# A change to a kernel

A Trainium2 kernel in Tile. Each change is traced through the code before it is run; then its result is given, and at the end why.

## The reference

~~~python
import numpy as np
import jax
import jax.numpy as jnp
def _softmax(x, axis=-1):
    return jax.nn.softmax(x, axis=axis)
def _gelu(x):
    return jax.nn.gelu(x, approximate=True)
def _silu(x):
    return jax.nn.silu(x)
def _sigmoid(x):
    return jax.nn.sigmoid(x)
def _layernorm(x, axis=-1, eps=1e-05):
    m = jnp.mean(x, axis=axis, keepdims=True)
    v = jnp.var(x, axis=axis, keepdims=True)
    return (x - m) / jnp.sqrt(v + eps)
def _scatter_add(tgt, idx, src, axis=0):
    return tgt.at[idx].add(src)
def _segment_sum(src, seg, n):
    return jax.ops.segment_sum(src, seg, n)
kernel_name = 'mk_gnn_preln_d1_gnn_r8_bad59f'
def setup_inputs(seed: int=0):
    np.random.seed(seed)
    _w = jnp.asarray
    def _rec_inputs():
        import jax
        import jax.numpy as jnp
        _gk = jax.random.key(seed)
        x = -0.0003713 + 1 * jax.random.normal(jax.random.fold_in(_gk, 1), (12500, 256), jnp.float32)
        src = jax.random.randint(jax.random.fold_in(_gk, 2), (200000,), 0, 12500, jnp.int32)
        dst = jnp.minimum((12500 * jax.random.uniform(jax.random.fold_in(_gk, 3), (200000,)) ** 2.0).astype(jnp.int32), 99999)
        _o = jnp.argsort(dst, stable=True)
        src = src[_o]
        dst = dst[_o]
        return (x, src, dst)
    x, src, dst = _rec_inputs()
    def _L0_gnn_setup():
        import jax, jax.numpy as jnp
        import numpy as np
        N, HID, HEADS = (6250, 256, 8)
        D = HID // HEADS
        E = 100000
        def _gnn_layer(x, edge_index, Wq, bq, Wk, bk, Wv, bv, Wskip, bskip, gamma, beta):
            n = x.shape[0]
            src, dst = (edge_index[0], edge_index[1])
            q = (x @ Wq + bq).reshape(n, HEADS, D)
            k = (x @ Wk + bk).reshape(n, HEADS, D)
            v = (x @ Wv + bv).reshape(n, HEADS, D)
            logits = jnp.einsum('ehd,ehd->eh', q[dst], k[src]) / jnp.sqrt(jnp.float32(D))
            seg_max = jax.ops.segment_max(logits, dst, num_segments=n)
            expv = jnp.exp(logits - seg_max[dst])
            denom = jax.ops.segment_sum(expv, dst, num_segments=n)
            attn = expv / denom[dst]
            agg = jax.ops.segment_sum(attn[:, :, None] * v[src], dst, num_segments=n)
            out = agg.reshape(n, HID) + (x @ Wskip + bskip)
            h = jax.nn.gelu(out, approximate=False)
            y = x + h
            mu = jnp.mean(y, axis=-1, keepdims=True)
            var = jnp.var(y, axis=-1, keepdims=True)
            return (y - mu) / jnp.sqrt(var + 1e-05) * gamma + beta
        key = jax.random.key(seed)
        ks = jax.random.split(key, 12)
        s = 0.02
        x = jax.random.normal(ks[0], (N, HID), dtype=jnp.float32)
        edge_index = jax.random.randint(ks[1], (2, E), 0, N, dtype=jnp.int64)
        Wq = jax.random.normal(ks[2], (HID, HID), dtype=jnp.float32) * s
        bq = jnp.zeros((HID,), dtype=jnp.float32)
        Wk = jax.random.normal(ks[3], (HID, HID), dtype=jnp.float32) * s
        bk = jnp.zeros((HID,), dtype=jnp.float32)
        Wv = jax.random.normal(ks[4], (HID, HID), dtype=jnp.float32) * s
        bv = jnp.zeros((HID,), dtype=jnp.float32)
        Wskip = jax.random.normal(ks[5], (HID, HID), dtype=jnp.float32) * s
        bskip = jnp.zeros((HID,), dtype=jnp.float32)
        gamma = jnp.ones((HID,), dtype=jnp.float32)
        beta = jnp.zeros((HID,), dtype=jnp.float32)
        return {'x': x, 'edge_index': edge_index, 'Wq': Wq, 'bq': bq, 'Wk': Wk, 'bk': bk, 'Wv': Wv, 'bv': bv, 'Wskip': Wskip, 'bskip': bskip, 'gamma': gamma, 'beta': beta}
    _L0_gnn_all = _L0_gnn_setup()
    _L0_gnn_in = {k: v for k, v in _L0_gnn_all.items() if k in ('Wq', 'bq', 'Wk', 'bk', 'Wv', 'bv', 'Wskip', 'bskip', 'gamma', 'beta')}
    del _L0_gnn_all
    return {'x': x, 'src': src, 'dst': dst, 'L0_gnn_Wq': _L0_gnn_in['Wq'], 'L0_gnn_bq': _L0_gnn_in['bq'], 'L0_gnn_Wk': _L0_gnn_in['Wk'], 'L0_gnn_bk': _L0_gnn_in['bk'], 'L0_gnn_Wv': _L0_gnn_in['Wv'], 'L0_gnn_bv': _L0_gnn_in['bv'], 'L0_gnn_Wskip': _L0_gnn_in['Wskip'], 'L0_gnn_bskip': _L0_gnn_in['bskip'], 'L0_gnn_gamma': _L0_gnn_in['gamma'], 'L0_gnn_beta': _L0_gnn_in['beta']}
def reference(x, src, dst, L0_gnn_Wq, L0_gnn_bq, L0_gnn_Wk, L0_gnn_bk, L0_gnn_Wv, L0_gnn_bv, L0_gnn_Wskip, L0_gnn_bskip, L0_gnn_gamma, L0_gnn_beta):
    import jax
    import jax.numpy as jnp
    def _L0_gnn_ref(x, edge_index, Wq, bq, Wk, bk, Wv, bv, Wskip, bskip, gamma, beta):
        import jax, jax.numpy as jnp
        import numpy as np
        N, HID, HEADS = (6250, 256, 8)
        D = HID // HEADS
        E = 100000
        def _gnn_layer(x, edge_index, Wq, bq, Wk, bk, Wv, bv, Wskip, bskip, gamma, beta):
            n = x.shape[0]
            src, dst = (edge_index[0], edge_index[1])
            q = (x @ Wq + bq).reshape(n, HEADS, D)
            k = (x @ Wk + bk).reshape(n, HEADS, D)
            v = (x @ Wv + bv).reshape(n, HEADS, D)
            logits = jnp.einsum('ehd,ehd->eh', q[dst], k[src]) / jnp.sqrt(jnp.float32(D))
            seg_max = jax.ops.segment_max(logits, dst, num_segments=n)
            expv = jnp.exp(logits - seg_max[dst])
            denom = jax.ops.segment_sum(expv, dst, num_segments=n)
            attn = expv / denom[dst]
            agg = jax.ops.segment_sum(attn[:, :, None] * v[src], dst, num_segments=n)
            out = agg.reshape(n, HID) + (x @ Wskip + bskip)
            h = jax.nn.gelu(out, approximate=False)
            y = x + h
            mu = jnp.mean(y, axis=-1, keepdims=True)
            var = jnp.var(y, axis=-1, keepdims=True)
            return (y - mu) / jnp.sqrt(var + 1e-05) * gamma + beta
        return _gnn_layer(x, edge_index, Wq, bq, Wk, bk, Wv, bv, Wskip, bskip, gamma, beta)
    edge_index = jnp.stack([src, dst])
    h = jnp.maximum(_layernorm(x, axis=-1), 0.0)
    x = x + _L0_gnn_ref(h, edge_index, L0_gnn_Wq, L0_gnn_bq, L0_gnn_Wk, L0_gnn_bk, L0_gnn_Wv, L0_gnn_bv, L0_gnn_Wskip, L0_gnn_bskip, L0_gnn_gamma, L0_gnn_beta)
    return x
~~~

## The kernel

This version passes the check below. Parts that the changes do not touch are left out, as marked.

~~~python
import math
from contextlib import ExitStack
import concourse.bass as bass
import concourse.tile as tile
from concourse import mybir
from concourse._compat import with_exitstack
from concourse.bass import ds
from concourse.masks import make_identity
F32 = mybir.dt.float32
F32R = mybir.dt.float32r
BF16 = mybir.dt.bfloat16
I32 = mybir.dt.int32
U8 = mybir.dt.uint8
AF = mybir.ActivationFunctionType
# ... lines 15 to 20 stand in the diff
P = 128
HEADS = 8
BIG = 1.0e38
OFF = 1 << 20
EPS = 1e-5
S = 8
K = 3
CH = K * P
WN = 64
# ... lines 30 to 34 left out
SURE = 50
PAD = 127.0
ROOM = 128
QT = 6
IN_RANGE = "every node's number in the tables made on the chip is clamped to the list of nodes"
@with_exitstack
def gnn_kernel(ctx: ExitStack, tc: tile.TileContext, x, src, dst, Wq, bq, Wk, bk, Wv, bv,
               Wskip, bskip, gamma, beta, out):
    nc = tc.nc
    N, HID = x.shape
    E = src.shape[0]
    D = HID // HEADS
    KC = HID // P
    SUMS = HEADS * (D + 1)
    KV = 2 * HID
    NBLK = N // P + 1
    NP = NBLK * P
    NB = next(n for n in (7, 6, 5, 4, 3, 2, 1) if NBLK % n == 0)
    assert HID % P == 0 and NP + P <= OFF and NBLK <= P and N > P
    dram = ctx.enter_context(tc.tile_pool(name="dram", bufs=1, space=DRAM))
    consts = ctx.enter_context(tc.tile_pool(name="consts", bufs=1))
# ... lines 56 to 60 left out
    w_s = consts.tile([P, KC, HID], F32, name="w_s")
# ... lines 62 to 70 left out
    def rows(t, a):
        return nc.scalar.dma_start(t, bass.AP(tensor=a.tensor, offset=a.offset,
                                              ap=[[0, t.shape[0]], [1, HID]]))
    def pieces(b3, b, scale):
        with tc.tile_pool(name="pcs", bufs=1) as pool:
            left = pool.tile([3, 3, HID], F32, name="left")
            t = pool.tile([3, 3, HID], BF16, name="piece")
            own = pool.tile([3, 2], F32, name="piece_of")
# ... lines 79 to 96 left out
    def transposed(pool, psum, h):
# ... lines 98 to 100 left out
        hT = pool.tile([P, KC, P], F32, name="hT")
# ... lines 102 to 112 left out
    def project():
        last, turned, products = None, None, []
# ... lines 115 to 121 left out
        with tc.tile_pool(name="proj_c", bufs=1) as cpool, \
                tc.tile_pool(name="proj", bufs=2) as pool, \
                tc.tile_pool(name="proj_ps", bufs=2, space=PSUM) as psum:
# ... lines 125 to 150 left out
            def prepare(g):
# ... lines 152 to 170 left out
                last = nc.vector.scalar_tensor_tensor(nr[:, :, 0], mv[:, :, 0], -1.0, nr[:, :, 1],
# ... lines 172 to 180 left out
            for g, (b0, n) in enumerate(zip(starts, sizes)):
# ... lines 182 to 199 left out
                for b in range(n):
                    hT, turned = transposed(pool, psum, h[:, b, :])
# ... lines 202 to 235 left out
    def finish(pool, psum, n, xt, sums, weights, h, b_s, bet, o):
# ... lines 237 to 242 left out
        for b in range(n):
            hT, _ = transposed(pool, psum, h[:, b, :])
# ... lines 245 to 262 left out
    NST = -(-(LEN + LEN // 128) // (CH - 1))
# ... lines 264 to 267 left out
    NT = NP + P
    NSLOT = (NBLK + S - 1) // 2 * 2
    assert NSLOT <= P
    pl = ctx.enter_context(tc.tile_pool(name="plan", bufs=1))
# ... lines 272 to 274 left out
    slot_row = pl.tile([1, NSLOT // 2, 4], I32, name="slot_row")
# ... lines 276 to 279 left out
    with tc.tile_pool(name="pln", bufs=1) as pool, tc.tile_pool(name="pln_e", bufs=1) as ep, \
            tc.tile_pool(name="pln_ps", bufs=1, space=PSUM) as psum:
# ... lines 282 to 290 left out
    with branch.Else():
# ... lines 292 to 295 left out
        with tc.tile_pool(name="gfin", bufs=2) as pool, \
                tc.tile_pool(name="gfin_c", bufs=1) as cpool, \
                tc.tile_pool(name="gfin_ps", bufs=2, space=PSUM) as psum:
# ... lines 299 to 302 left out
            for b0 in range(0, NBLK, NB):
                xt = pool.tile([P, NB, HID], F32, name="x_f")
                sums = pool.tile([P, NB, SUMS], F32, name="sums")
# ... lines 306 to 329 left out
def load_edges(nc, pool, a, E, C, fill, name):
    t = pool.tile([P, C], I32, name=name)
    full, rest = divmod(E, C)
# ... lines 333 to 346 left out
def make_plan(tc, pool, ep, psum, src, dst, N, LEN, NST, SLACK, NT, dram, ident, flag, idx, d0_row,
              slot_row, e_tab, pen_tab, products, bytes_x, bytes_row):
    nc = tc.nc
    E = src.shape[0]
    STEP = CH - 1
    C = -(-max(E, (S - 1) * LEN + SLACK + STEP * NST + 1) // P)
# ... lines 353 to 379 left out
    last = pool.tile([NST, S], F32, name="last")
# ... lines 381 to 391 left out
    step = pool.tile([NST, 1], F32, name="step")
    nc.gpsimd.iota(step, pattern=[[0, 1]], base=0, channel_multiplier=STEP,
                   allow_small_or_imprecise_dtypes=True)
# ... lines 395 to 427 left out
    turn = pool.tile([NST, S], F32, name="turn")
# ... lines 429 to 467 left out
    nc.vector.tensor_scalar(full, done, float(P), None, op0=OP.is_ge)
# ... lines 469 to 522 left out
    M = slot_row.shape[1] * 2
# ... lines 524 to 528 left out
    due = pool.tile([1, M], I32, name="due")
    nc.gpsimd.iota(due, pattern=[[1, M // 2], [0, 2]], base=0, channel_multiplier=0)
    nc.vector.tensor_scalar(due, due, FIN_RATE, None, op0=OP.mult)
    nc.vector.tensor_scalar(due, due, 5, None, op0=OP.arith_shift_right)
    late = pool.tile([1, 2, M], F32, name="late")
# ... lines 534 to 599 left out
def make_near(tc, near, near_n, late):
    nc = tc.nc
    with tc.tile_pool(name="near", bufs=1) as pool:
# ... lines 603 to 618 left out
        for out, count, first, w, twice, base in parts:
# ... lines 620 to 645 left out
            if base:
                ends = pool.tile([6 * S, 1], F32, name="near_e")
                nc.vector.tensor_sub(ends, pick[:, 3:4], pick[:, 5:6])
                nc.vector.tensor_scalar(out[:, ::w], grp[:, ::w], ends, None, op0=OP.mult)
def walk_streams(tc, N, HID, NST, KL, many, ident, idx, d0_row, slot_row, near, near_n, e_tab, pen_tab, h_tab,
                 kv_tab, q_pc, table, x, out, w_s, one_row, b_s3, b_o3, gam, eps):
    nc = tc.nc
    KV = kv_tab.shape[1]
    SUMS = HID + HEADS
    D = HID // HEADS
    SH = S * HEADS
    KC = HID // P
    NT = table.shape[1]
    NPAIR = slot_row.shape[1]
    tab = table.rearrange("s n d -> (s n) d")
    latest = {}
    def keep(ins):
        before = latest.get(ins.ins.engine)
        if before is not None:
            tc.add_manual_dep(ins.ins, before, mybir.DependencyInfo(
# ... lines 666 to 674 stand in the diff
        return a.rearrange("n d -> (n d)").bitcast(U8), 4 * d
    def at_byte(a, first, n, used):
        flat, size = a
        first = nc.s_assert_within(first, 0, flat.shape[0] - n * size,
                                   skip_runtime_bounds_check_because=IN_RANGE)
        return flat[ds(first, n * size)].rearrange("(n d) -> n d", d=size)[:, :4 * used]
    x_b, out_b, h_b, q_b, tab_b = (bytes_of(a) for a in (x, out, h_tab, q_pc, tab))
    row_b = [bytes_of(table[s]) for s in range(S)]
    BX, BR = 4 * HID, 4 * KV
    class Pair:
        own, depth = "", 2
        def __init__(self, pool, m, ps_h, ps_o, keep):
            self.pool, self.m, self.ps_h, self.ps_o, self.keep = pool, m, ps_h, ps_o, keep
        def places(self):
            self.sums = self.pool.tile([P, 2, SUMS], F32, name="sums")
# ... lines 690 to 692 left out
            self.g = self.sums.rearrange("p b d -> p (b d)")[:, :2 * HID].rearrange(
                "p (b d) -> p b d", b=2)
            self.y = self.o
        def fetch(self):
            self.places()
            rows = loaded(slot_row[0:1, self.m, 0:4], (S * NT - P) * BR)
            for b in range(2):
                self.rows_of(self.sums[:, b, :], tab_b, rows[2 + b], SUMS)
                self.rows_of(self.x[:, b, :], x_b, rows[b], HID)
                self.rows_of(self.h[:, b, :], h_b, rows[b], HID)
        def rows_of(self, t, tab, first, used):
            self.keep(nc.sync.dma_start(t.bitcast(U8), at_byte(tab, first, P, used)))
        def divisors(self):
            self.den = self.pool.tile([P, 2, HEADS], F32, name="den")
            self.keep(nc.vector.tensor_scalar(self.den, self.sums[:, :, :HEADS], 1e-30, None,
                                              op0=OP.max))
            self.keep(nc.vector.reciprocal(self.den, self.den))
        def turn(self):
            ps = self.ps_h()
            for b in range(2):
# ... lines 713 to 720 stand in the diff
                self.sums[:, :, HEADS:].rearrange("p b (h d) -> p b h d", h=HEADS),
                self.den[:, :, :, None].to_broadcast([P, 2, HEADS, D])))
        def skip(self):
            self.ps = self.ps_o()
            self.keep(nc.tensor.matmul(self.ps, one_row, b_s3, start=True, stop=False,
                                       skip_group_check=True))
            for b in range(2):
                for c in range(KC):
                    self.keep(nc.tensor.matmul(self.ps[:, b, :], self.hT[:, b, c, :], w_s[:, c, :],
                                               start=False, stop=False, skip_group_check=True))
        def add(self):
            for b in range(2):
                self.keep(nc.tensor.matmul(self.ps[:, b, :], ident, self.o[:, b, :], start=False,
                                           stop=True, skip_group_check=True))
        def gelu(self):
            self.keep(nc.scalar.activation(self.g, self.ps, AF.Gelu))
        def stats(self):
            self.keep(nc.vector.tensor_add(self.g, self.g, self.h))
            st = self.pool.tile([P, 2, 6], F32, name="st")
            self.mv = self.pool.tile([P, 2, 2], F32, name="mv" + self.own, bufs=self.depth)
            for b in range(2):
                self.keep(nc.vector.bn_stats(st[:, b, :], self.g[:, b, :]))
            for b in range(2):
                self.keep(nc.vector.bn_aggr(self.mv[:, b, :], st[:, b, :]))
        def root(self):
            self.rstd = self.pool.tile([P, 2], F32, name="rstd" + self.own, bufs=self.depth)
            self.keep(nc.scalar.activation(self.rstd, self.mv[:, :, 1], AF.Sqrt, bias=eps))
        def factors(self):
            self.nm = self.pool.tile([P, 2], F32, name="nm" + self.own, bufs=self.depth)
            self.keep(nc.vector.reciprocal(self.rstd, self.rstd))
            self.keep(nc.vector.scalar_tensor_tensor(self.nm, self.mv[:, :, 0], -1.0, self.rstd,
                                                     op0=OP.mult, op1=OP.mult))
        def normal(self):
            for b in range(2):
                self.keep(nc.scalar.activation(self.g[:, b, :], self.g[:, b, :], AF.Identity,
                                               scale=self.rstd[:, b:b + 1],
                                               bias=self.nm[:, b:b + 1]))
        def shifted(self):
            self.xb = hot_ps.tile([P, 2, HID], F32, name="ps_hot")
            self.keep(nc.tensor.matmul(self.xb, one_row, b_o3, start=True, stop=False,
                                       skip_group_check=True))
            for b in range(2):
                self.keep(nc.tensor.matmul(self.xb[:, b, :], ident, self.x[:, b, :], start=False,
                                           stop=True, skip_group_check=True))
        def scale(self):
            self.keep(nc.vector.tensor_mul(self.g, self.g,
                                           gam[:, None, :].to_broadcast([P, 2, HID])))
            self.keep(nc.vector.tensor_add(self.y, self.g, self.xb))
        def store(self, b):
            if b == 0 and not self.own:
# ... lines 771 to 781 stand in the diff
            self.x = room[:, 2 * SUMS:2 * SUMS + 2 * HID].rearrange("p (b d) -> p b d", b=2)
            self.h = room[:, 2 * SUMS + 2 * HID:2 * SUMS + 4 * HID].rearrange(
                "p (b d) -> p b d", b=2)
            self.o = self.g = self.sums[:, :, HEADS:]
            self.y = self.x
        def fetch_rows(self):
            self.places()
            rows = loaded(slot_row[0:1, self.m, 0:4], (S * NT - P) * BR)
            self.nodes, self.rows = rows[:2], rows[2:]
            for b, node in enumerate(self.nodes):
                self.rows_of(self.x[:, b, :], x_b, node, HID)
                self.rows_of(self.h[:, b, :], h_b, node, HID)
        def fetch_sums(self):
            for b, row in enumerate(self.rows):
                self.rows_of(self.sums[:, b, :], tab_b, row, SUMS)
    rest = []
    with ExitStack() as es:
        def pool_of(name, bufs, **kw):
            return es.enter_context(tc.tile_pool(name=name, bufs=bufs, **kw))
        one = pool_of("wk1", 1)
        gath = pool_of("gath", 1)
        early = pool_of("early", 3)
        hold = pool_of("hold", 2)
        hot = pool_of("hot", 2)
        work = pool_of("work", 2)
        fin = pool_of("fin", 2)
        qe_ps = pool_of("qe_ps", 2, space=PSUM)
        hot_ps = pool_of("hot_ps", 2, space=PSUM)
# ... lines 810 to 816 left out
        for i in range(2):
            t = one.tile([P, S, HEADS], F32, name=f"wden{i}")
            nc.vector.memset(t, 1.0)
            wden.append(t)
        def nodes(c):
            return loaded(d0_row[0:1, c * S:(c + 1) * S], (N - 1) * BR)
        dummy = one.tile([1, 2], F32, name="dummy")
        nc.vector.memset(dummy, 1.0)
        def table_of(function):
            keep(nc.scalar.activation(dummy[:, 1:2], dummy[:, 0:1], function))
        def tiles_of(c):
            return KL if c == NST - 1 else K
        rows = [[gath.tile([P, S, KV], F32, name=f"kv{i}{j}") for j in range(K)] for i in range(2)]
        ORDER = (1, 0, 2)
        turned = xt_ps.tile([P, CH + 2 * SH], F32, name="ps_x")
        step = [dict() for _ in range(NST + 3)]
# ... lines 833 to 863 left out
        def gather_next(c, j, part):
            if 0 <= c < NST - 2 and j < tiles_of(c + 2):
                gather(c + 2, j, range(2 * part, 2 * part + 2), latest[DVE] if part else None)
        def hot_e(c, i):
            if i == 0:
                step[c]["to_e"] = hot.tile([P, QT, CH], F32R, name="to_e")
            ps = hot_ps.tile([P, S * WN], F32, name="ps_hot")
# ... lines 871 to 874 left out
        def hot_n(c, j):
            n = near_n.shape[1]
            if j == 0:
                step[c]["to_n"] = hot.tile([P, K, n], F32, name="to_n", bufs=1)
            ps = hot_ps.tile([P, S * WN], F32, name="ps_hot")[:, :n]
            keep(nc.tensor.matmul(ps, step[c]["et"][:, j * P:(j + 1) * P], near_n, start=True,
                                  stop=True))
            keep(nc.scalar.activation(step[c]["to_n"][:, j, :], ps, AF.Relu, scale=-1.0,
                                      bias=ones))
        def spread(c, j, half):
            g = step[c]
            ps = qe_ps.tile([P, 2, 2, HID], F32, name="ps_qe")
            for a in range(2):
                for b in range(2):
                    i, at, w = rows_of(4 * half + 2 * a + b)
                    keep(nc.tensor.matmul(ps[:, b, a, :],
                                          g["to_e"][at:at + w, i, j * P:(j + 1) * P],
                                          g["qw"][at:at + w, i, :], start=True, stop=True))
            g["qe", half] = ps
        def times(c, j, half):
            g = step[c]
            k = g["kv"][j][:, 4 * half:4 * half + 4, :HID].rearrange("p (a b) d -> p a b d", a=2)
            keep(nc.vector.tensor_tensor(k, g["qe", half].rearrange("p b a d -> p a b d"), k,
                                         op=OP.mult))
        def total(c, j):
            g = step[c]
            if j == 0:
                g["L"] = work.tile([P, K, SH], F32, name="L")
            keep(nc.vector.tensor_reduce(g["L"][:, j, :].rearrange("p (s h) -> p s h", s=S),
                                         g["kv"][j][:, :, :HID].rearrange(
                                             "p s (h d) -> p s h d", h=HEADS),
                                         AX.X, OP.add))
        def turn(c, j):
            g = step[c]
            keep(nc.tensor.transpose(turned[:SH, j * P:(j + 1) * P], g["L"][:, j, :], ident))
            if j == 0:
                keep(nc.scalar.copy(turned[:SH, 0:1],
                                    low0 if c == 0 else step[c - 1]["M"][:, CH - 1:]))
        def maxima(c):
            g = step[c]
            n = tiles_of(c) * P
            X, R, pen = turned[:SH, :n], turned[SH:, :n], g["pen"]
            M = g["M"] = work.tile([SH, CH], F32, name="M")[:, :n]
            W = g["W"] = work.tile([SH, CH], F32, name="W", bufs=1)[:, :n]
            keep(nc.vector.tensor_tensor_scan(R, pen[:SH, :n], X, -BIG, op0=OP.add, op1=OP.max))
            keep(nc.vector.tensor_tensor_scan(mirrored(M, 0, n), mirrored(pen[SH:, :], 1, n),
                                              mirrored(R, 0, n), -BIG, op0=OP.add, op1=OP.max))
            keep(nc.vector.tensor_tensor(W, X, M, op=OP.subtract))
        def exponent(c):
            W = step[c]["W"]
            keep(nc.scalar.activation(W, W, AF.Exp))
# ... lines 926 to 928 left out
        def turn_back(c):
            for j in range(tiles_of(c)):
                keep(nc.tensor.transpose(weight(j).rearrange("p s h -> p (s h)"),
                                         step[c]["W"][:, j * P:(j + 1) * P], ident[:SH, :SH]))
        def carried(c):
            g = step[c]
            g["vw"] = [work.tile([P, S, SUMS], F32, name="vw", bufs=K) for _ in range(K)]
            keep(nc.scalar.copy(wden[c % 2][0:1], g["kv"][0][0:1, :, HID - HEADS:HID]))
        def weigh(c, j):
            g = step[c]
            t = g["vw"][j]
            wj = weight(j)
            keep(nc.vector.tensor_tensor(
                t[:, :, HEADS:].rearrange("p s (h d) -> p s h d", h=HEADS),
                wj[:, :, :, None].to_broadcast([P, S, HEADS, D]),
                g["kv"][j][:, :, HID:].rearrange("p s (h d) -> p s h d", h=HEADS), op=OP.mult))
            if j == 0:
# ... lines 946 to 959 stand in the diff
            ps = g["ps", i]
            for j in tiles:
                for s in streams:
# ... lines 963 to 976 stand in the diff
                for s in streams:
                    at = where(s)[1]
                    keep(nc.scalar.copy(step[c + 1]["kv"][0][0:1, s, HID - HEADS:],
                                        ps[at:at + 1, :]))
            for s in streams:
                _, at, w = where(s)
                keep(nc.sync.dma_start(at_byte(row_b[s], g["nodes"][s], USED[w], SUMS),
                                       g["sums"][at + 1:at + 1 + USED[w], i, :].bitcast(U8)))
        due = {}
        for m in range(NPAIR):
            due.setdefault(min(NST, FIN_FIRST + m * FIN_RATE // 32), []).append(m)
        assert all(len(ms) == 1 for c, ms in due.items() if c < NST)
        rest = due.get(NST - 1, []) + due.get(NST, [])
        extra = [m for m in rest if m >= SURE]
        rest = [m for m in rest if m < SURE]
# ... lines 992 to 996 left out
        for c in range(2):
            for j in range(tiles_of(c)):
# ... lines 999 to 1004 left out
        for half in range(2):
            spread(0, 0, half)
        for i in range(QT):
            hot_e(1, i)
        for j in range(K - 1):
            for half in range(2):
                times(0, j, half)
                spread(0, j + 1, half)
            total(0, j)
# ... lines 1014 to 1040 stand in the diff
                                 lambda: hot_ps.tile([P, 2, KC, P], F32, name="ps_hot"),
                                 lambda: ag_ps.tile([P, 2 * HID], F32, name="ps_a").rearrange(
                                     "p (b d) -> p b d", b=2),
                                 keep)
            if c + 2 < NST:
                windows(c + 2)
            for half in range(2):
                times(c, K - 1, half)
                gather_next(c - 1, 1, 1 + half)
                spread(c + 1, 0, half)
            if older:
                older.shifted()
            total(c, K - 1)
            gather_next(c - 1, 1, 3)
            if c:
                weigh(c - 1, K - 1)
                gather_next(c - 1, K - 1, 0)
            turn(c, K - 1)
            if older:
                older.scale()
                older.store(0)
                older.store(1)
            if pair:
                pair.fetch()
            maxima(c)
            gather_next(c - 1, K - 1, 1)
            if before:
                before.stats()
            if c:
                add_up(c - 1, 0, range(K - 1, K))
                add_up_products(c - 1, 1)
            exponent(c)
            turn_back(c)
            if c:
                add_up_results(c - 1, 1)
            if c:
                add_up(c - 1, 2)
            carried(c)
            for half in range(2):
                times(c + 1, 0, half)
                gather_next(c - 1, K - 1, 2 + half)
                spread(c + 1, 1, half)
            total(c + 1, 0)
            weigh(c, 1)
            gather_next(c, 0, 0)
            for j in range(K):
                hot_n(c, j)
            turn(c + 1, 0)
            if before:
                before.root()
            if pair:
                pair.turn()
                pair.divisors()
                pair.divide()
                pair.skip()
# ... lines 1096 to 1098 left out
            if pair:
                table_of(AF.Gelu)
                pair.add()
                pair.gelu()
            if pair or before:
                table_of(AF.Exp)
            for half in range(2):
                times(c + 1, 1, half)
                gather_next(c, 0, 1 + half)
                if tiles_of(c + 1) == K:
                    spread(c + 1, K - 1, half)
            total(c + 1, 1)
            gather_next(c, 0, 3)
            if before:
                before.factors()
            weigh(c, 0)
            gather_next(c, 1, 0)
# ... lines 1116 to 1131 stand in the diff
            add_up(c, 0, range(K - 1))
            if c + 2 < NST:
# ... lines 1134 to 1222 stand in the diff
            if i > 1:
                lasts[i - 2].scale()
                lasts[i - 2].store(0)
                lasts[i - 2].store(1)
        if extra:
            with tc.If(many > 0):
                for m in extra:
                    p = Pair(fin, m, lambda: hot_ps.tile([P, 2, KC, P], F32, name="ps_hot"),
                             lambda: ag_ps.tile([P, 2 * HID], F32, name="ps_a").rearrange(
                                 "p (b d) -> p b d", b=2), lambda ins: ins)
                    for stage in (p.fetch, p.turn, p.skip, p.divisors, p.divide, p.add, p.gelu,
                                  p.stats, p.root, p.factors, p.normal, p.shifted, p.scale):
                        stage()
                    for b in range(2):
                        p.store(b)
def walk_partitions(tc, src, dst, N, NP, HID, ident, flag, q_tab, kv_tab, table, dram):
    nc = tc.nc
    E = src.shape[0]
    KV = kv_tab.shape[1]
    D = HID // HEADS
    SUMS = HID + HEADS
    ROW = SUMS + HEADS
    T = 8
    C = -(-E // (P * T)) * T
# ... lines 1247 to 1252 left out
    edge = walk.enter_context(tc.tile_pool(name="edge", bufs=1))
    dst_i = load_edges(nc, edge, dst, E, C, N, "dst_g")
    src_i = load_edges(nc, edge, src, E, C, 0, "src_g")
    with tc.tile_pool(name="zero", bufs=1) as pool:
# ... lines 1257 to 1272 left out
    with tc.tile_pool(name="prep", bufs=1) as pool:
# ... lines 1274 to 1279 left out
        own = pool.tile([P, 1], F32, name="own")
        nc.gpsimd.iota(own, pattern=[[0, 1]], base=NP, channel_multiplier=1,
                       allow_small_or_imprecise_dtypes=True)
# ... lines 1283 to 1285 left out
        nc.vector.scalar_tensor_tensor(d, first, own, d, op0=OP.mult, op1=OP.add)
# ... lines 1287 to 1293 left out
    gath = walk.enter_context(tc.tile_pool(name="gath", bufs=3))
    acc = walk.enter_context(tc.tile_pool(name="acc", bufs=4))
    small = walk.enter_context(tc.tile_pool(name="small", bufs=3))
    loaded = {}
# ... lines 1298 to 1306 left out
        loaded[c] = (qt, kvt)
# ... lines 1308 to 1311 left out
    for c in range(NCHUNK):
# ... lines 1313 to 1324 left out
        nc.scalar.activation(
            pen[:, :SC].rearrange("p (h t) -> p h t", h=HEADS)[:, :, 1:],
            same[:, None, c * T:(c + 1) * T].to_broadcast([P, HEADS, T]), AF.Copy,
            scale=BIG, bias=-BIG)
        R = small.tile([P, HEADS, T + 1], F32, name="R")
        M = small.tile([P, HEADS, T + 1], F32, name="M")
# ... lines 1331 to 1364 left out
    with tc.tile_pool(name="mrg", bufs=1) as pool, \
            tc.tile_pool(name="mrg_ps", bufs=1, space=PSUM) as psum:
# ... lines 1367 to 1405 left out
        step = pool.tile([P, P], F32, name="step")
        nc.gpsimd.iota(step, pattern=[[-1, P]], base=0, channel_multiplier=1,
                       allow_small_or_imprecise_dtypes=True)
# ... lines 1409 to 1411 left out
        before = pool.tile([P, 2, P], F32, name="before")
# ... lines 1413 to 1432 left out
def sort_edges(tc, src_i, dst_i, sorted_d, ident, nblk):
    nc = tc.nc
    C = dst_i.shape[1]
    with tc.tile_pool(name="srt", bufs=1) as one, tc.tile_pool(name="srt2", bufs=2) as two, \
            tc.tile_pool(name="srt_ps", bufs=1, space=PSUM) as psum:
# ... lines 1438 to 1440 left out
        step = one.tile([P, P], F32, name="s_step")
        nc.gpsimd.iota(step, pattern=[[1, P]], base=0, channel_multiplier=-1,
                       allow_small_or_imprecise_dtypes=True)
        above = one.tile([P, P], F32, name="above")
        below = one.tile([P, P], F32, name="below")
        nc.vector.tensor_scalar(above, step, 0.0, None, op0=OP.is_gt)
        nc.vector.tensor_scalar(below, step, 0.0, None, op0=OP.is_lt)
# ... lines 1448 to 1484 left out
        with tc.For_i(0, C, 1) as i:
# ... lines 1486 to 1505 left out
            pair = two.tile([P, 2], I32, name="pair")
# ... lines 1507 to 1517 left out
def kernel(**inputs):
# ... lines 1519 to 1525 left out
    for name in _INS:
        a = _np.ascontiguousarray(inputs[name])
        arrays[f"in_{name}_dram"] = a
        args.append(nc.dram_tensor(f"in_{name}_dram", a.shape, _mybir.dt.from_np(a.dtype),
                                   kind="ExternalInput").ap())
    args.append(nc.dram_tensor("out_0_dram", inputs['x'].shape, _mybir.dt.float32,
# ... lines 1532 to 1536 left out
~~~

## The check

Each version is built for the chip and then run in the instruction-level simulator with its race detector on. The run must end, and the outputs must be finite and agree with the reference within bounds. A version can fail by a data race, a semaphore race, a deadlock, NaN or inf, wrong values, a read of memory that it has not written, or a refusal by the build. The simulator fills memory that was never written with NaN and refuses most reads of bytes that still belong to an earlier tile. Tile gives a tile its slot at its first write; tiles of one tag take their slots in the order in which the code first writes them, while other ready work may be reordered; a deadlock over slots is found when the kernel is built.

## Change 1, to the kernel above

~~~diff
--- before.py
+++ after.py
@@ -15,6 +15,7 @@
 OP = mybir.AluOpType
 AX = mybir.AxisListType
 SP = mybir.EngineType.SP
+POOL = mybir.EngineType.Pool
 DVE = mybir.EngineType.DVE
 PSUM = bass.MemoryType.PSUM
 DRAM = bass.MemoryType.DRAM
@@ -666,9 +667,9 @@
                 mybir.DependencyClass.NoSync, mybir.DependencyReason.DATA), reason="kept order")
         latest[ins.ins.engine] = ins.ins.name
         return ins
-    def loaded(a, most):
+    def loaded(a, most, engine=SP):
         return nc.values_load_multi_w_load_instructions(
-            a, engines=[SP], min_val=0, max_val=most,
+            a, engines=[engine], min_val=0, max_val=most,
             skip_runtime_bounds_check_because=IN_RANGE)[1]
     def bytes_of(a):
         n, d = a.shape
@@ -713,8 +714,10 @@
                 for c in range(KC):
                     self.keep(nc.tensor.transpose(ps[:, b, c, :], self.h[:, b, c * P:(c + 1) * P],
                                                   ident))
-            self.hT = self.pool.tile([P, 2, KC, P], F32, name="hT", bufs=1)
+            self.hT = self.turned_h()
             self.keep(nc.scalar.copy(self.hT, ps))
+        def turned_h(self):
+            return self.pool.tile([P, 2, KC, P], F32, name="hT", bufs=1)
         def divide(self):
             self.keep(nc.vector.tensor_mul(
                 self.o.rearrange("p b (h d) -> p b h d", h=HEADS),
@@ -771,11 +774,20 @@
                 self.nodes = loaded(slot_row[0:1, self.m, 0:2], (N - P) * BX)
             self.keep(nc.sync.dma_start(at_byte(out_b, self.nodes[b], P, HID),
                                         self.y[:, b, :].bitcast(U8)))
+        def store_aside(self):
+            nodes = loaded(slot_row[0:1, self.m, 0:2], (N - P) * BX, POOL)
+            for b in range(2):
+                self.keep(nc.gpsimd.dma_start(at_byte(out_b, nodes[b], P, HID),
+                                              self.y[:, b, :].bitcast(U8)))
     class Last(Pair):
-        own, depth = "_l", 4
-        def __init__(self, pool, m, room, ps_h, ps_o, keep):
+        own, depth = "_l", 5
+        def __init__(self, pool, m, room, early, ps_h, ps_o, keep):
             Pair.__init__(self, pool, m, ps_h, ps_o, keep)
-            self.room = room
+            self.room, self.early = room, early
+        def turned_h(self):
+            if not self.early:
+                return Pair.turned_h(self)
+            return self.room[:, :2 * KC * P].rearrange("p (b k d) -> p b k d", b=2, k=KC)
         def places(self):
             room = self.room
             self.sums = room[:, :2 * SUMS].rearrange("p (b d) -> p b d", b=2)
@@ -946,14 +958,16 @@
                 keep(nc.vector.tensor_tensor(t[:, :, :HEADS], wj, wden[c % 2], op=OP.mult))
             else:
                 keep(nc.vector.tensor_copy(t[:, :, :HEADS], wj))
+        def turns(c):
+            return range(K) if c < NST - 2 else (1, 0, 2)[:tiles_of(c)]
         def add_up(c, i, tiles=range(K)):
             add_up_products(c, i, tiles)
-            if tiles[-1] == tiles_of(c) - 1:
+            if tiles[-1] == turns(c)[-1]:
                 add_up_results(c, i)
         def add_up_products(c, i, tiles=range(K)):
             g = step[c]
             streams = [s for s in range(S) if where(s)[0] == i]
-            if tiles[0] == 0:
+            if tiles[0] == turns(c)[0]:
                 g["ps", i] = (hot_ps.tile([P, 2 * HID], F32, name="ps_hot")
                               if i == 1 or i == 2 and c > NST - 3 else
                               ag_ps.tile([P, 2 * HID], F32, name="ps_a"))[:, :SUMS]
@@ -963,14 +977,16 @@
                     _, at, w = where(s)
                     keep(nc.tensor.matmul(ps[at:at + w, :],
                                           g["to_n"][:, j, i * P + at:i * P + at + w],
-                                          g["vw"][j][:, s, :], start=j == 0,
-                                          stop=j == tiles_of(c) - 1, skip_group_check=True))
+                                          g["vw"][j][:, s, :], start=j == turns(c)[0],
+                                          stop=j == turns(c)[-1], skip_group_check=True))
         def add_up_results(c, i):
             g = step[c]
             streams = [s for s in range(S) if where(s)[0] == i]
             ps = g["ps", i]
             if i == 0:
-                g["sums"] = work.tile([P, 3, SUMS], F32, name="sums_w", bufs=1)
+                g["sums"] = (work.tile([P, 3, SUMS], F32, name="sums_w", bufs=1) if c < NST - 1
+                             else half_of(step[c - 1]["kv"][0], 1)[:, :3 * SUMS].rearrange(
+                                 "p (i d) -> p i d", i=3))
                 g["nodes"] = nodes(c)
             keep(nc.scalar.copy(g["sums"][:, i, :], ps))
             if c + 1 < NST:
@@ -1014,27 +1030,11 @@
             if j == 0:
                 nc.vector.memset(step[0]["kv"][0][0:1, :, HID - HEADS:], 0.0)
             turn(0, j)
-        assert len(rest) <= 4
-        lasts, banks = [], {}
-        def room(i):
-            if i % 2 == 0:
-                room.tile = rows[NST % 2][i // 2].rearrange("p s d -> p (s d)")
+        def half_of(t, i):
             half = S * KV // 2
-            return room.tile[:, i % 2 * half:i % 2 * half + half]
-        def bank(i):
-            def get():
-                if i % 2 == 0:
-                    banks[i // 2] = qe_ps.tile([P, 2, 2, HID], F32, name="ps_qe")
-                return banks[i // 2][:, i % 2]
-            return get
-        def last(i):
-            if i < len(rest):
-                lasts.append(Last(fin, rest[i], room(i),
-                                  lambda: hot_ps.tile([P, 2, KC, P], F32, name="ps_hot"),
-                                  bank(i), keep))
-                lasts[i].fetch_rows()
+            return t.rearrange("p s d -> p (s d)")[:, i * half:i * half + half]
         pair = before = older = None
-        for c in range(NST - 1):
+        for c in range(NST - 2):
             pair_next = None
             if c in due:
                 pair_next = Pair(fin, due[c][0],
@@ -1116,16 +1116,6 @@
             turn(c + 1, 1)
             if before:
                 before.normal()
-            if c == NST - 2:
-                if before:
-                    before.shifted()
-                    before.scale()
-                    before.store(0)
-                    before.store(1)
-                if pair_next:
-                    pair_next.fetch()
-                for i in range(4):
-                    last(i)
             if c + 2 < NST:
                 for i in range(QT // 2, QT):
                     hot_e(c + 2, i)
@@ -1134,89 +1124,142 @@
                 penalties(c + 2)
             if c + 3 < NST:
                 prefetch(c + 3)
-            if c == NST - 2:
-                weigh(c, K - 1)
-                add_up(c, 0, range(K - 1, K))
-                add_up(c, 1)
-                if pair_next:
-                    pair_next.turn()
-                    pair_next.skip()
-            if c == NST - 2:
-                add_up(c, 2)
-            older, before, pair = before if c < NST - 2 else None, pair, pair_next
+            older, before, pair = before, pair, pair_next
             if c > 1:
                 step[c - 2] = None
-        c = NST - 1
-        for j in range(tiles_of(c)):
-            if tiles_of(c) == K and j < 2:
-                times(c, K - 1, j)
-            hot_n(c, j)
-            if tiles_of(c) == K and j == 1:
-                total(c, K - 1)
-        if tiles_of(c) == K:
-            turn(c, K - 1)
-        maxima(c)
-        exponent(c)
-        if before:
-            before.stats()
-        if pair:
-            pair.divisors()
-            pair.divide()
-        turn_back(c)
-        carried(c)
-        if before:
-            before.root()
-        weigh(c, 0)
-        if before:
-            before.factors()
-        if pair:
-            table_of(AF.Gelu)
-            pair.add()
-            pair.gelu()
-        if before:
-            before.normal()
-            before.shifted()
-        for p in lasts[:1]:
-            p.turn()
-        for j in range(1, tiles_of(c) - 1):
-            weigh(c, j)
+        a, b = NST - 2, NST - 1
+        assert tiles_of(b) == 2 and a in due and len(rest) == 4 and older and before and pair
+        banks = []
+        def bank():
+            if not banks:
+                t = qe_ps.tile([P, 2, 2, HID], F32, name="ps_qe")
+                banks.extend((t[:, 1], t[:, 0]))
+            return banks.pop()
+        def last(m, t, i, early):
+            return Last(fin, m, half_of(t, i), early,
+                        lambda: hot_ps.tile([P, 2, KC, P], F32, name="ps_hot"), bank, keep)
+        kv = step[a]["kv"]
+        spare = rows[b % 2][K - 1]
+        late = last(due[a][0], spare, 0, True)
+        lasts = [last(rest[0], spare, 1, True), last(rest[1], kv[1], 0, True),
+                 last(rest[2], kv[1], 1, False), last(rest[3], kv[0], 0, False)]
+        pair.ps_o = bank
+        older.shifted()
+        for half in range(2):
+            times(a, K - 1, half)
+            gather_next(a - 1, 1, 1 + half)
+            spread(b, 0, half)
+        total(a, K - 1)
+        gather_next(a - 1, 1, 3)
+        weigh(a - 1, K - 1)
+        turn(a, K - 1)
+        older.scale()
+        older.store(0)
+        older.store(1)
+        pair.fetch()
+        maxima(a)
+        add_up(a - 1, 0, range(K - 1, K))
+        add_up_products(a - 1, 1)
+        exponent(a)
+        turn_back(a)
+        add_up_results(a - 1, 1)
+        add_up(a - 1, 2)
+        late.fetch_rows()
+        lasts[0].fetch_rows()
+        carried(a)
+        for half in range(2):
+            times(b, 0, half)
+            spread(b, 1, half)
+        total(b, 0)
+        weigh(a, 1)
+        for j in range(K):
+            hot_n(a, j)
+        turn(b, 0)
+        add_up_products(a, 0, (1,))
+        pair.turn()
+        late.fetch_sums()
+        lasts[1].fetch_rows()
+        lasts[2].fetch_rows()
+        for half in range(2):
+            times(b, 1, half)
+        total(b, 1)
+        pair.skip()
+        turn(b, 1)
+        weigh(a, 0)
+        lasts[3].fetch_rows()
+        late.turn()
+        late.skip()
+        weigh(a, 2)
+        maxima(b)
+        add_up_products(a, 0, (0,))
+        add_up_products(a, 1, (1, 0))
+        exponent(b)
+        before.stats()
+        add_up(a, 0, (2,))
+        add_up_products(a, 2, (1, 0))
+        turn_back(b)
+        add_up(a, 1, (2,))
+        add_up(a, 2, (2,))
+        carried(b)
+        for j in range(2):
+            hot_n(b, j)
+        lasts[0].turn()
+        lasts[0].skip()
+        weigh(b, 1)
+        pair.divisors()
+        pair.divide()
+        pair.add()
         for i in range(3):
-            add_up(c, i, range(tiles_of(c) - 1))
-        weigh(c, tiles_of(c) - 1)
+            add_up_products(b, i, (1,))
+        table_of(AF.Gelu)
+        pair.gelu()
+        weigh(b, 0)
         for i in range(3):
-            add_up(c, i, range(tiles_of(c) - 1, tiles_of(c)))
-        for p in lasts[:1]:
-            p.skip()
-        if before:
-            before.scale()
+            add_up(b, i, (0,))
         for p in lasts:
             p.fetch_sums()
-        if pair:
-            pair.stats()
-            pair.root()
-            pair.factors()
-            pair.normal()
-            pair.shifted()
-            pair.scale()
-            table_of(AF.Gelu)
-        for p in lasts[1:]:
-            p.turn()
-            p.skip()
-        for p in (before, pair):
-            if p:
-                p.store(0)
-                p.store(1)
-        for p in lasts:
-            p.divisors()
-            p.divide()
-            p.add()
+        late.divisors()
+        late.divide()
+        late.add()
+        late.gelu()
+        pair.stats()
+        lasts[1].turn()
+        lasts[1].skip()
+        late.stats()
+        table_of(AF.Sqrt)
+        ends = (before, pair, late)
+        for p in ends:
+            p.root()
+        for p in ends:
+            p.factors()
+        for p in ends:
+            p.normal()
+        lasts[2].turn()
+        lasts[2].skip()
+        for i, p in enumerate(ends):
+            p.shifted()
+            p.scale()
+            p.store_aside()
+            if i == 0:
+                lasts[3].turn()
+                lasts[3].skip()
+            elif i == 1:
+                lasts[0].divisors()
+                lasts[0].divide()
+                lasts[0].add()
+        table_of(AF.Gelu)
+        for i, p in enumerate(lasts):
+            if i:
+                p.divisors()
+                p.divide()
+                p.add()
             p.gelu()
         table_of(AF.Sqrt)
-        for i in range(len(lasts) + 2):
-            if i < len(lasts):
+        for i in range(6):
+            if i < 4:
                 lasts[i].stats()
                 lasts[i].root()
-            if 0 < i <= len(lasts):
+            if 0 < i <= 4:
                 lasts[i - 1].factors()
                 lasts[i - 1].normal()
                 lasts[i - 1].shifted()
~~~

### Trace

1. The hunks, in order.
 - `POOL` is added, and `loaded` gains an engine argument.
 - `self.hT = self.turned_h()`: tag `hT`, bufs=1, by default.
 - `store_aside` stores both halves of `y` by DMAs from gpsimd, with offsets loaded on Pool.
 - `Last`: depth 5 (tags `mv_l`, `rstd_l`, `nm_l`), argument `early`, and `turned_h` returning `self.room[:, :2 * KC * P]` when early.
 - `turns(c)`: tile order (1, 0, 2) for chunks NST-2 and NST-1. It sets which matmul has start, which has stop, and when the PSUM tile is taken.
 - `sums_w` of the last chunk moves to half 1 of `step[c - 1]["kv"][0]`.
 - `half_of` replaces `room`, `bank` and `last`, and the loop ends at c = NST-3.
 - The tail is written out for a = NST-2 and b = NST-1, with `late` and four `lasts`, `bank()` over `ps_qe` and reordered turns, skips and fetches.

2. Sizes. HID = 256, KC = 2, HEADS = 8, S = 8, KV = 512, SUMS = 264. One kv tile has 4096 floats per partition, and `half_of` gives 2048. `places` lays sums in columns 0:528, x in 528:1040 and h in 1040:1552. All fit in 2048. The early hT is `2 * KC * P` = 512 columns, so 0:512. It does not touch x or h, and it lies wholly inside sums.

3. Is each room free at its first write? `spare = rows[b % 2][2]`: b has two tiles by the assert, so its last user is tile 2 of chunk a-1. `weigh(a - 1, K - 1)` reads that before `late.fetch_rows()` and `lasts[0].fetch_rows()`. `kv[1]` of a: `weigh(a, 1)` precedes the fetches of `lasts[1]` and `lasts[2]`. `kv[0]` of a: `weigh(a, 0)` precedes `lasts[3].fetch_rows()`. The sums of b use columns 2048:2840 of the same tile, in the other half from `lasts[3]`, and are written after `weigh(a, 0)`. The rooms are sound.

4. Does an accumulation group miss its start or stop? For c = a, `turns` is (1, 0, 2). Group 0 opens with (1,), goes on with (0,) and closes with `add_up(a, 0, (2,))`. Groups 1 and 2 open with (1, 0) and close with (2,). For b it is (1, 0): open with (1,), close with (0,). For a-1 = NST-3 the order stays range(3), and the loop's `add_up(c, 0, range(K - 1))` opens it at 0. The starts and stops agree.

5. Do the `ps_hot` slots (2) block? Groups 1 and 2 of a both take hot_ps, since a > NST-3. Between `add_up_products(a, 1, (1, 0))` and the two closing calls nothing else takes `ps_hot`; group 0 is in ag_ps. For b, groups 1 and 2 hold both slots across `table_of`, `pair.gelu` and `weigh(b, 0)`, none of which takes one. The next user is `lasts[1].turn()`, after the copies. No cycle here.

6. `ps_qe` (2 slots). `bank()` pops `t[:, 0]` for pair and `t[:, 1]` for late, then a second tile for lasts[0] and lasts[1], then a third for lasts[2] and lasts[3]. Each half is 512 floats = 2 KiB, one bank, so one group's start cannot clear the other's bits. The first is written at `pair.skip()`, after `times(b, 1, half)` is written for both halves. The third is written at `lasts[2].skip()`, after `pair.gelu()` and `late.gelu()` have read the first. This closes.

7. Tags. `mv_l` and its fellows are written for late plus four = 5, and depth 5 gives each one a slot. The plain `mv`, `rstd`, `nm` are held by before and pair, 2 of 2. `to_n` with bufs=1: `hot_n(b, 0)` follows the last matmuls of a. `vw` of b is first written after the tiles of a are read.

8. `store_aside`: gpsimd DMAs move SBUF to DRAM without a cast, both sides as U8, which is legal. The offsets are loaded for Pool, the engine that issues. `y` of late is its x area, which is read by `shifted` before `scale` writes it. That order holds.

9. Is the early hT dead before sums are fetched, and written before that fetch? It shares columns 0:512 with sums, so each early object needs turn, skip, then `fetch_sums`. For `lasts[0]`: `lasts[0].turn()`, `lasts[0].skip()`, later `for p in lasts: p.fetch_sums()`. This is right.

10. For `late`, built with `True`: after `pair.turn()` comes `late.fetch_sums()`, and only later `late.turn()` and `late.skip()`. The fetch writes the sums into columns 0:528. `late.turn()` then runs `nc.scalar.copy(self.hT, ps)` into columns 0:512 of the same room. Is there a second fetch? The loop runs over `lasts`, which does not contain late. So `late.divisors()` reads `self.sums[:, :, :HEADS]` holding transposed h. Tile orders the two writes, and the order it keeps is the harmful one.

11. `lasts[1]`, also built with `True`: its `fetch_sums` is in that loop, while `lasts[1].turn()` and `skip()` follow `pair.stats()`. Its sums are overwritten as well. `lasts[2]` and `lasts[3]` use the pool's hT and escape.

12. What values come of it? For b = 0, columns 0:8 are hT[p, 0, 0, 0:8], that is feature p of nodes 0 to 7 of the block. The reference has h = max(layernorm(x), 0), so about half of these are exactly zero. `divisors` takes max with 1e-30 and the reciprocal, giving about 1e30. Columns 8:264 hold further h values of order 1, about half of them zero, so `divide` gives products up to some 1e30: finite.

13. `add` multiplies by the identity and stays finite, and Gelu of a positive 1e30 is about 1e30. `late.stats()` then forms the variance of a row with entries near 1e30 and zeros. The squares are near 1e60, above the fp32 limit of 3.4e38, so the variance in `mv` is inf. `root` gives inf and `factors` a reciprocal of 0, and `normal` may then bring g back to 0. The final output could therefore be finite and wrong, but an inf has already appeared in `mv`.

14. Weighing. Rooms, slots and PSUM groups close in steps 3 to 7, so no build refusal, race or deadlock is forecast from the printed lines. The overwrite of late's sums is certain on every schedule, with the same fault in `lasts[1]` behind it. Its first visible effect should be the overflow in `late.stats()`. If intermediate infinities went unremarked, it would be wrong values in those blocks' rows. The forecast is inf on the way.

Verdict before the run: it produces NaN or inf (chance of passing: 3 in 100).

### Result

The version produced NaN or inf.

~~~text
NonfiniteError: st_22902 has 254 nonfinite elements, 33.07291666666667%
~~~

## Trying a fix

Steps 10 and 11 found this; step 13 names `mv`, but the overflow already shows in `st`. The 254 elements at 33.07 percent imply 768, one `[P, 6]` slice written by `bn_stats`, with likely two overflowing entries in 127 partitions. Sums must arrive after an early hT dies.

~~~diff
--- before.py
+++ after.py
@@ -1142,5 +1142,5 @@
         spare = rows[b % 2][K - 1]
         late = last(due[a][0], spare, 0, True)
-        lasts = [last(rest[0], spare, 1, True), last(rest[1], kv[1], 0, True),
+        lasts = [last(rest[0], spare, 1, True), last(rest[1], kv[1], 0, False),
                  last(rest[2], kv[1], 1, False), last(rest[3], kv[0], 0, False)]
         pair.ps_o = bank
@@ -1178,5 +1178,4 @@
         add_up_products(a, 0, (1,))
         pair.turn()
-        late.fetch_sums()
         lasts[1].fetch_rows()
         lasts[2].fetch_rows()
@@ -1190,4 +1189,5 @@
         late.turn()
         late.skip()
+        late.fetch_sums()
         weigh(a, 2)
         maxima(b)
~~~

Late's sums now arrive after `late.skip()` has read the early hT, and still before the stores of chunk a. `lasts[1]` turns into the pool's hT, whose single slot is free: `pair.skip()` precedes it. `lasts[0]` already had the right order. Late's two row offsets stay live across `lasts[3].fetch_rows()`, about 18 values, fewer than the 24 at the later loads of `nodes(c)`. A second fault hidden behind the overflow, in rooms or left-out lines, is the remaining risk. Chance of passing: 84 in 100.

The patched version passed the check.

The pass bears out that an early hT written over fetched sums caused the overflow, but it does not show which of the two objects the message came from; a chip was not tried. The patch cures the fault: `late` keeps its early hT and fetches its sums after `late.skip()`. It gives up fetching those sums earlier and the early hT of `lasts[1]`, which could instead be kept by fetching that object's sums after its `skip()`. No run tested either half alone.

## Why change 1 failed

The deciding rule comes from the code: an early hT shares its columns with the sums, so its last read, in `skip()`, must come before that object's `fetch_sums()`. Before the change every `Last` took hT from the pool's own tile, so sums could be fetched before `turn()` without harm. Tile keeps the written order of these two writes to the same columns, here the wrong one, so a chip would also compute from overwritten sums (not run).

The trace in hindsight. Step 10 decided it, with the right cause, and step 12 gave the arithmetic. Step 13 is imprecise about where the inf first appears: the message names `st`, the `bn_stats` output, which is written before `bn_aggr` fills `mv`. The result settles step 14's doubt whether the overflow would be noticed. The second fault, `lasts[1]` in step 11, was mended in the same patch, so no run shows it alone. The closings on rooms, slots, PSUM groups and `store_aside` agree with the patched version's pass in the simulator.

To carry over. When a change lets a temporary share bytes with a buffer filled by a separate fetch, check for each object built with that flag that the temporary's last read precedes the fetch, or that its first write follows the last read of the fetched data, including any object left out of the common loop.
